# Message-passing graph network followed by a graph transformer layer with edge features

A Trainium2 kernel in raw Bass, and a series of changes to it. Each change is traced through the code, then its result is given.

The kernel runs as a chain of phases, each one `nc.Block()` with a separate instruction stream for SP, PE, ACT, DVE and GpSimd. In most phases the streams loop over blocks of 1024 node rows or pairs of 512-edge groups, with two buffers `b` that take turns. Explicit semaphores order producers, consumers and DMAs, and `gate` adds an increment of the issuing engine's own semaphore ahead of many DMAs. The engines meet at the end of every `Block`: `setup`, for example, clears `dst_stored` directly after the `Block` in which SP waits for it. Edge results are added into `g.sums` and `g.attn_sums` by indirect scatter-add DMAs that GpSimd issues one after another.

## The inputs

The reference program's inputs, by name, type and shape:

~~~text
x: float32 [50000, 128]
src: int32 [50000]
dst: int32 [50000]
edge_attr_128: float32 [50000, 128]
L0_gnn_Wm1: float32 [256, 256]
L0_gnn_bm1: float32 [256]
L0_gnn_Wm2: float32 [256, 128]
L0_gnn_bm2: float32 [128]
L0_gnn_Wn: float32 [256, 128]
L0_gnn_bn: float32 [128]
L1_gnn_WQ: float32 [128, 128]
L1_gnn_WK: float32 [128, 128]
L1_gnn_WV: float32 [128, 128]
L1_gnn_WE: float32 [128, 128]
L1_gnn_gamma1: float32 [128]
L1_gnn_beta1: float32 [128]
L1_gnn_gamma2: float32 [128]
L1_gnn_beta2: float32 [128]
L1_gnn_W1: float32 [128, 256]
L1_gnn_b1: float32 [256]
L1_gnn_W2: float32 [256, 128]
L1_gnn_b2: float32 [128]
~~~

## The kernel

This version passes the check below. Parts that the changes do not touch are left out, as marked.

~~~python
from contextlib import ExitStack
import concourse.bass as bass
from concourse import mybir
F32 = mybir.dt.float32
I32 = mybir.dt.int32
ALU = mybir.AluOpType
ACT = mybir.ActivationFunctionType
AX = mybir.AxisListType
P = 128
D = 128
ROWS = 8
BLOCK = P * ROWS
HALF = BLOCK // 2
TILES = 4
GROUP = P * TILES
HEADS = 8
DH = D // HEADS
AT = D + HEADS
LN_EPS = 1e-5
BN_EPS = 1e-5
ATTN_EPS = 1e-6
CLIP = 5.0
def rows_of(table, first, n=BLOCK, rows=ROWS):
    return table[bass.ds(first, n), :].rearrange("(p r) c -> p (r c)", r=rows)
def parts_of(n):
    whole = n - n % 16
    return [(a, b) for a, b in ((0, whole), (whole, n)) if b > a]
def gate(g, eng):
    eng.sem_inc(g.gates[eng.engine], 1)
class Graph:
    def __init__(self, nc, ctx, args):
        self.nc = nc
        self.__dict__.update(args)
        self.N = self.x.shape[0]
        self.E = self.src.shape[0]
        self.BLOCKS = -(-self.N // BLOCK)
        self.GROUPS = -(-self.E // GROUP)
        self.NP = self.BLOCKS * BLOCK
        self.EP = self.GROUPS * GROUP
# ... lines 40 to 45 left out
        def dram(name, shape, dt=F32):
            return nc.dram_tensor(name, shape, dt)
        self.gates = {eng.engine: ctx.enter_context(nc.semaphore(f"gate{n}"))
# ... lines 49 to 57 left out
        def sb(name, shape, dt=F32):
            return ctx.enter_context(nc.sbuf_tensor(name, shape, dt))
# ... lines 60 to 79 left out
def setup(g):
    nc = g.nc
    G = g.GROUPS
    with ExitStack() as ctx:
        def sb(name, shape, dt=F32):
            return ctx.enter_context(nc.sbuf_tensor(name, shape, dt))
        sems = []
        def sem(name):
            sems.append(nc.alloc_semaphore(name))
            return sems[-1]
# ... lines 90 to 93 left out
        bm2_wide = sb("bm2_wide", [P, P])
        ones = sb("ones", [P, P])
        edge_rows = sb("edge_rows", [P, 2, GROUP], I32)
        edge_rows_f = sb("edge_rows_f", [P, 2, GROUP])
        clipped = sb("clipped", [P, TILES, G])
        ps_edges = ctx.enter_context(nc.psum_tensor("ps_edges", [P, 2, TILES, P], F32))
        ps_turn = ctx.enter_context(nc.psum_tensor("ps_turn", [P, 512], F32))
        ps_fold = ctx.enter_context(nc.psum_tensor("ps_fold", [P, 512], F32))
        filled = sem("filled")
        ones_ready = sem("ones_ready")
        ident_ready = sem("ident_ready")
        ends_loaded = sem("ends_loaded")
        dst_stored = sem("dst_stored")
        weights_loaded = sem("weights_loaded")
        ends_converted = sem("ends_converted")
        ends_turned = sem("ends_turned")
        dst_clipped = sem("dst_clipped")
        rows_ready = sem("rows_ready")
        wm2_turned = sem("wm2_turned")
        fold_inputs = sem("fold_inputs")
        folded = sem("folded")
        fold_copied = sem("fold_copied")
        block = ctx.enter_context(nc.Block())
        def column(v):
            return v.rearrange("(a p) -> p a", p=P)
        loads = [
# ... lines 120 to 135 left out
            (g.gammas[:, 1:2], column(g.L1_gnn_gamma2)),
            (g.betas[:, 0:1], column(g.L1_gnn_beta1)),
            (g.betas[:, 1:2], column(g.L1_gnn_beta2)),
        ]
        @block.sync
        def _(sp):
            sp.wait_ge(filled, 2)
            whole = (G - 1) * GROUP
            for k, ends in enumerate((g.src, g.dst)):
                sp.dma_start(edge_rows[0:G - 1, k, :],
                             ends[0:whole].rearrange("(g e) -> g e", e=GROUP)).then_inc(ends_loaded, 16)
                sp.dma_start(edge_rows[G - 1:G, k, 0:g.TAIL_EDGES],
                             ends[whole:g.E].rearrange("(g e) -> g e", g=1)).then_inc(ends_loaded, 16)
            sp.dma_start(g.dst_padded[0:g.E], g.dst).then_inc(dst_stored, 16)
            if g.EP > g.E:
                sp.wait_ge(ends_loaded, 64)
                gate(g, sp)
                sp.dma_start(g.dst_padded[g.E:g.EP].rearrange("(a e) -> a e", a=1),
                             edge_rows[G - 1:G, 1, g.TAIL_EDGES:GROUP]).then_inc(dst_stored, 16)
            sp.wait_ge(dst_stored, 32 if g.EP > g.E else 16)
        @block.gpsimd
        def _(pool):
            pool.memset(ones[:, :], 1.0).then_inc(ones_ready, 1)
            pool.wait_ge(ones_ready, 1)
            pool.affine_select(out=g.ident[:, :], in_=ones[:, :], compare_op=ALU.is_equal, fill=0.0, base=0,
                               pattern=[[-1, P]], channel_multiplier=1).then_inc(ident_ready, 1)
        @block.scalar
        def _(act):
            for to, of in loads:
                act.dma_start(to, of, allow_slow_non_contiguous=True).then_inc(weights_loaded, 16)
            act.wait_ge(weights_loaded, 16 * len(loads))
            act.wait_ge(ones_ready, 1)
            act.activation(bm2_wide[:, :], ones[:, :], ACT.Copy, scale=bm2_col[:, 0:1]).then_inc(fold_inputs, 1)
            act.wait_ge(wm2_turned, 1)
            act.copy(Wm2_turned[:, :], ps_turn[:, 0:2 * D]).then_inc(fold_inputs, 1)
        @block.tensor
        def _(pe):
            pe.wait_ge(ident_ready, 1)
# ... lines 174 to 189 left out
        def _(dve):
            dve.memset(edge_rows[:, 0, :], 0).then_inc(filled, 1)
            dve.memset(edge_rows[:, 1, :], g.SPARE).then_inc(filled, 1)
            dve.memset(g.eps_col[:, :], LN_EPS)
            dve.memset(g.gather_rows[:, :, :], 0).then_inc(rows_ready, 1)
# ... lines 195 to 203 left out
            dve.wait_ge(dst_clipped, 1)
            dve.tensor_copy(by_tile[:, TILES:2 * TILES, :], clipped[:, :, :])
            dve.wait_ge(folded, 1)
            dve.tensor_copy(g.Wm2n_sb[:, :, :], ps_fold[:, 0:2 * D].rearrange("p (a n) -> p a n", a=2))
            dve.tensor_copy(g.bm2n_all[:, :], ps_fold[:, 2 * D:3 * D]).then_inc(fold_copied, 1)
    nc.clear_and_free_semaphores(sems)
    nc.all_engine_barrier()
def start_sums(g):
    nc = g.nc
    with ExitStack() as ctx:
        def sb(name, shape, dt=F32):
            return ctx.enter_context(nc.sbuf_tensor(name, shape, dt))
        sems = []
        def sem(name):
            sems.append(nc.alloc_semaphore(name))
            return sems[-1]
# ... lines 220 to 223 left out
        earlier = sb("earlier", [P, P])
        ones = sb("ones_a", [P, P])
        spare_i = sb("spare_i", [P, 1], I32)
        spare = sb("spare", [P, 1])
# ... lines 228 to 231 left out
        ps_turn = [ctx.enter_context(nc.psum_tensor(f"ps_turn_a{h}", [P, 512], F32)) for h in range(2)]
        ps_sum = [ctx.enter_context(nc.psum_tensor(f"ps_sum_a{h}", [P, 512], F32)) for h in range(2)]
        x_loaded = [sem(f"x_loaded{b}") for b in range(2)]
        x_turned = [sem(f"x_turned{h}") for h in range(2)]
        x_copied = [sem(f"x_copied{h}") for h in range(2)]
        projected = [sem(f"projected{h}") for h in range(2)]
        bias_added = [sem(f"bias_added{h}") for h in range(2)]
        sums_stored = [sem(f"sums_stored{b}") for b in range(2)]
        targets_loaded = [sem(f"targets_loaded{h}") for h in range(2)]
        counted = [sem(f"counted{h}") for h in range(2)]
        earlier_ready = sem("earlier_ready")
        spare_ready = sem("spare_ready")
        pieces = parts_of(g.TAIL_PARTS)
        block = ctx.enter_context(nc.Block())
        @block.sync
        def _(sp):
            def load(i, b, last=False):
                n = i * 2 + b
                sp.wait_ge(x_turned[1], i * 2)
                gate(g, sp)
                if last:
                    for a, z in pieces:
                        sp.dma_start(x_in[b][a:z, :], rows_of(g.x, n * BLOCK + a * ROWS, (z - a) * ROWS)
                                     ).then_inc(x_loaded[b], 16)
                else:
                    sp.dma_start(x_in[b][:, :], rows_of(g.x, n * BLOCK)).then_inc(x_loaded[b], 16)
                for h in range(2):
                    sp.wait_ge(counted[h], n)
                    gate(g, sp)
                    sp.dma_start(targets[h][:, :], g.dst_padded[bass.ds(n * BLOCK + h * GROUP, GROUP)]
                                 .partition_broadcast(P)).then_inc(targets_loaded[h], 16)
            with sp.Fori(0, g.BLOCKS // 2) as i:
                load(i, 0)
                load(i, 1)
            load(g.BLOCKS // 2, 0, last=True)
        @block.tensor
        def _(pe):
            def body(i, b, last=False):
                n = i * 2 + b
                pe.wait_ge(x_loaded[b], i * 16 + 16 * (len(pieces) if last else 1))
                for h in range(2):
                    pe.wait_ge(x_copied[h], n)
                    for r in range(4):
                        at = (4 * h + r) * D
                        mm = pe.transpose(ps_turn[h][:, r * P:(r + 1) * P], x_in[b][:, at:at + D], g.ident[:, :])
                    mm.then_inc(x_turned[h], 1)
                for h in range(2):
                    pe.wait_ge(x_copied[h], n + 1)
# ... lines 280 to 289 left out
        def _(act):
            def body(i, b):
                n = i * 2 + b
                for h in range(2):
                    act.wait_ge(x_turned[h], n + 1)
                    act.copy(turned[h][:, :], ps_turn[h][:, :]).then_inc(x_copied[h], 1)
            with act.Fori(0, g.BLOCKS // 2) as i:
                body(i, 0)
                body(i, 1)
            body(g.BLOCKS // 2, 0)
# ... lines 300 to 335 left out
        def _(pool):
            pool.memset(ones[:, :], 1.0).then_inc(earlier_ready, 1)
            pool.wait_ge(earlier_ready, 1)
            pool.affine_select(out=earlier[:, :], in_=ones[:, :], compare_op=ALU.is_gt, fill=0.0, base=0,
                               pattern=[[-1, P]], channel_multiplier=1).then_inc(earlier_ready, 1)
            pool.iota(spare_i[:, :], pattern=[[0, 1]], base=g.N, channel_multiplier=1).then_inc(earlier_ready, 1)
            def store(i, b):
                n = i * 2 + b
                for h in range(2):
                    pool.wait_ge(bias_added[h], n + 1)
                gate(g, pool)
                pool.dma_start(rows_of(g.sums, n * BLOCK), new_sums[b][:, :]).then_inc(sums_stored[b], 16)
            with pool.Fori(0, g.BLOCKS // 2) as i:
                store(i, 0)
                store(i, 1)
            store(g.BLOCKS // 2, 0)
            for b in range(2):
                pool.wait_ge(sums_stored[b], 16 * ((g.BLOCKS + 1 - b) // 2))
    nc.clear_and_free_semaphores(sems)
    nc.all_engine_barrier()
def update_nodes(g, s, k):
    nc = g.nc
    n0 = k * g.BLOCKS
    slot0 = [k * ((g.BLOCKS + 1 - b) // 2) for b in range(2)]
    with ExitStack() as ctx:
        def sb(name, shape):
            return ctx.enter_context(nc.sbuf_tensor(f"{name}_u{k}", shape, F32))
# ... lines 363 to 366 left out
        ps_turn = [ctx.enter_context(nc.psum_tensor(f"ps_turn_u{k}{h}", [P, 512], F32)) for h in range(2)]
        ps_sum = [ctx.enter_context(nc.psum_tensor(f"ps_sum_u{k}{h}", [P, 512], F32)) for h in range(2)]
        block = ctx.enter_context(nc.Block())
        def over_blocks(eng, body):
            with eng.Fori(0, g.BLOCKS // 2) as i:
                body(i * 2, i, 0)
                body(i * 2 + 1, i, 1)
            body(g.BLOCKS - 1, g.BLOCKS // 2, 0)
        @block.sync
        def _(sp):
            def load(n, i, b):
                sp.wait_ge(s["rectified"][b], i + slot0[b])
                gate(g, sp)
                sp.dma_start(sums_in[b][:, :], rows_of(g.sums, n * BLOCK)).then_inc(s["sums_loaded"][b], 16)
            over_blocks(sp, load)
        @block.scalar
        def _(act):
            def body(n, i, b):
                act.wait_ge(s["sums_loaded"][b], (i + slot0[b]) * 16 + 16)
                act.wait_ge(s["h_stored"][b], (i + slot0[b]) * 16)
                act.activation(h_out[b][:, :], sums_in[b][:, :], ACT.Relu).then_inc(s["rectified"][b], 1)
                for h in range(2):
                    act.wait_ge(s["h_turned"][h], n + n0 + 1)
                    act.copy(turned[h][:, :], ps_turn[h][:, :]).then_inc(s["h_copied"][h], 1)
            over_blocks(act, body)
# ... lines 392 to 410 left out
        def _(dve):
            def body(n, i, b):
                for h in range(2):
                    dve.wait_ge(s["h_projected"][h], n + n0 + 1)
                    dve.wait_ge(s["sums_stored"][b], (i + slot0[b]) * 16)
                    dve.tensor_tensor(
                        new_sums[b][:, h * HALF:(h + 1) * HALF].rearrange("p (r c) -> p r c", c=D),
                        ps_sum[h][:, :].rearrange("p (r c) -> p r c", c=D),
                        g.bn_all[:, :].unsqueeze(1).broadcast_to([P, 4, D]), ALU.add).then_inc(s["sum_ready"][h], 1)
            over_blocks(dve, body)
        @block.gpsimd
        def _(pool):
            def store(n, i, b):
                pool.wait_ge(s["rectified"][b], i + slot0[b] + 1)
                gate(g, pool)
                pool.dma_start(rows_of(g.h_table, n * BLOCK), h_out[b][:, :]).then_inc(s["h_stored"][b], 16)
                for h in range(2):
                    pool.wait_ge(s["sum_ready"][h], n + n0 + 1)
                gate(g, pool)
                pool.dma_start(rows_of(g.sums, n * BLOCK), new_sums[b][:, :]).then_inc(s["sums_stored"][b], 16)
            over_blocks(pool, store)
            for b in range(2):
                done = 16 * (slot0[b] + (g.BLOCKS + 1 - b) // 2)
                pool.wait_ge(s["h_stored"][b], done)
                pool.wait_ge(s["sums_stored"][b], done)
def gather_and_scatter(g, s, pool, runs, gathers, scatter, n_pairs):
    def rows(table, index):
        return dict(in_=table, in_offset=bass.IndirectOffsetOnAxis(ap=index, axis=0))
    def gather(b, j):
        for into, table, index in gathers(b, j):
            pool.indirect_dma_start(out=into, out_offset=None, **rows(table, index)).then_inc(s["gathered"][b], 16)
    def scatter_tile(i, b, j):
        if j:
            pool.wait_ge(s["scattered"][b], (i + runs) * 16 * TILES + 16 * j)
        else:
            pool.wait_ge(s["scattered"][1 - b], (i + runs + b) * 16 * TILES)
        gate(g, pool)
        table, index, rows_in = scatter(b, j)
        pool.indirect_dma_start(out=table, out_offset=bass.IndirectOffsetOnAxis(ap=index, axis=0),
                                in_=rows_in, in_offset=None, compute_op=ALU.add).then_inc(s["scattered"][b], 16)
    def step(i, with_scatter):
        for b in range(2):
            pool.wait_ge(s["numbers_ready"][b], i + runs + runs // n_pairs + 1)
            gate(g, pool)
            for j in range(TILES):
                gather(b, j)
                if with_scatter:
                    if j == 0:
                        pool.wait_ge(s["result_ready"][b], i + runs)
                        gate(g, pool)
                    scatter_tile(i - 1, b, j)
    step(0, False)
    with pool.Fori(1, n_pairs) as i:
        step(i, True)
    for b in range(2):
        pool.wait_ge(s["result_ready"][b], n_pairs + runs)
        gate(g, pool)
        for j in range(TILES):
            scatter_tile(n_pairs - 1, b, j)
    for b in range(2):
        pool.wait_ge(s["scattered"][b], 16 * TILES * (n_pairs + runs))
def pass_messages(g, s, k, table, zeros=None):
    nc = g.nc
    PAIRS = g.GROUPS // 2
    runs = k * PAIRS
    with ExitStack() as ctx:
        def sb(name, shape, dt=F32):
            return ctx.enter_context(nc.sbuf_tensor(f"{name}_m{k}", shape, dt))
        def ps(name):
            return ctx.enter_context(nc.psum_tensor(f"{name}_m{k}", [P, 512], F32))
# ... lines 481 to 495 left out
        def _(pool):
            gather_and_scatter(
                g, s, pool, runs,
                lambda b, j: [(gathered[b][e][:, j, :], table, numbers[b][:, e * TILES + j:e * TILES + j + 1])
                              for e in range(2)],
                lambda b, j: (g.sums[:, :], targets_to[b][:, j:j + 1], result[b][:, j, :]), PAIRS)
        @block.sync
        def _(sp):
            with sp.Fori(0, PAIRS) as i:
                for b in range(2):
                    sp.wait_ge(s["same_ready"][b], i + runs)
                    gate(g, sp)
                    sp.dma_start(targets[b][:, :], g.dst_padded[bass.ds(i * 2 * GROUP + b * GROUP, GROUP)]
                                 .partition_broadcast(P)).then_inc(s["targets_loaded"][b], 16)
                    if zeros is not None:
                        sp.dma_start(rows_of(g.attn_sums, i * 2 * GROUP + b * GROUP, GROUP, TILES),
                                     zeros).then_inc(s["zeros_stored"], 16)
            if zeros is not None:
                sp.wait_ge(s["zeros_stored"], 16 * g.GROUPS)
        @block.tensor
        def _(pe):
            with pe.Fori(0, PAIRS) as i:
                for b in range(2):
# ... lines 519 to 534 left out
                    for m in range(2):
                        pe.wait_ge(s["hidden_ready"][m], n + 1)
                    pe.wait_ge(s["messages_ready"], n)
                    for j in range(TILES):
                        for m in range(2):
                            mm = pe.matmul(ps_msg[:, j * D:(j + 1) * D], hidden[m][:, j * P:(j + 1) * P],
                                           g.Wm2n_sb[:, m, :], start=(m == 0), stop=(m == 1))
                    mm.then_inc(s["messages_summed"], 1)
                    pe.wait_ge(s["messages_ready"], n + 1)
                    pe.wait_ge(s["same_ready"][b], i + runs + 1)
                    pe.wait_ge(s["result_ready"][1 - b], i + runs + b)
                    for j in range(TILES):
                        mm = pe.matmul(ps_sum[:, j * D:(j + 1) * D], same[b][:, j, :], messages[:, j, :],
                                       start=True, stop=True)
                    mm.then_inc(s["combined"], 1)
        @block.scalar
        def _(act):
            for b in range(2):
                act.copy(numbers[b][:, :], g.gather_rows[:, b, :]).then_inc(s["numbers_ready"][b], 1)
            with act.Fori(0, PAIRS) as i:
                for b in range(2):
# ... lines 556 to 565 left out
                    act.copy(targets_to[b][:, :], g.scatter_rows[:, bass.ds(i * 2 + b, 1), :]
                             .rearrange("p a t -> p (a t)"))
                    act.wait_ge(s["combined"], n + 1)
                    act.copy(result[b][:, :, :].rearrange("p j c -> p (j c)"),
                             ps_sum[:, :]).then_inc(s["result_ready"][b], 1)
        @block.vector
        def _(dve):
            with dve.Fori(0, PAIRS) as i:
                for b in range(2):
# ... lines 575 to 584 left out
                    dve.tensor_scalar(hidden[1][:, :], ps_hidden[1][:, :], g.bm1_col[:, 1:2], 0.0, ALU.add,
                                      ALU.max).then_inc(s["hidden_ready"][1], 1)
                    dve.wait_ge(s["messages_summed"], n + 1)
                    dve.tensor_tensor(messages[:, :, :], ps_msg[:, :].rearrange("p (j c) -> p j c", c=D),
                                      g.bm2n_all[:, :].unsqueeze(1).broadcast_to([P, TILES, D]),
                                      ALU.add).then_inc(s["messages_ready"], 1)
def over_blocks(g, eng, body):
    with eng.Fori(0, g.BLOCKS // 2) as i:
        body(i * 2, i, 0, False)
        body(i * 2 + 1, i, 1, False)
    body(g.BLOCKS - 1, g.BLOCKS // 2, 0, True)
# ... lines 596 to 612 left out
def finish_messages(g, s):
    nc = g.nc
    with ExitStack() as ctx:
        def sb(name, shape, dt=F32):
            return ctx.enter_context(nc.sbuf_tensor(f"{name}_f", shape, dt))
        def ps(name, n=512):
            return ctx.enter_context(nc.psum_tensor(f"{name}_f", [P, n], F32))
# ... lines 620 to 635 left out
        def _(sp):
            def load(n, i, b, last):
                sp.wait_ge(s["residual_added"], i * 2)
                gate(g, sp)
                sp.dma_start(sums_in[b][:, :], rows_of(g.sums, n * BLOCK)).then_inc(s["sums_loaded"][b], 16)
                for a, z in pieces if last else [(0, P)]:
                    sp.dma_start(x_in[b][a:z, :], rows_of(g.x, n * BLOCK + a * ROWS, (z - a) * ROWS)
                                 ).then_inc(s["x_loaded"][b], 16)
            over_blocks(g, sp, load)
        @block.vector
        def _(dve):
            def body(n, i, b, last):
                dve.wait_ge(s["sums_loaded"][b], i * 16 + 16)
                dve.wait_ge(s["x_loaded"][b], i * 16 + 16 * (len(pieces) if last else 1))
                dve.wait_ge(s["normed"], n)
                dve.scalar_tensor_tensor(out=total[:, :], in0=sums_in[b][:, :], scalar=0.0, in1=x_in[b][:, :],
                                         op0=ALU.max, op1=ALU.add).then_inc(s["residual_added"], 1)
                dve.wait_ge(s["x1_stored"][b], i * 16)
                dve.wait_ge(s["q_copied"][1], i * 2)
                layer_norm(g, dve, s, total, stats, moments, inverse, x1[b], n)
            over_blocks(g, dve, body)
# ... lines 657 to 678 left out
        def _(act):
            def body(n, i, b, last):
                act.wait_ge(s["row_moments"], n + 1)
                act.activation(inverse[:, :, :], moments[:, :, 1:2], ACT.Sqrt,
                               bias=g.eps_col[:, 0:1]).then_inc(s["rooted"], 1)
                for h in range(2):
                    act.wait_ge(s["x1_turned"][h], n + 1)
                    act.copy(turned[h][:, :], ps_turn[h][:, :]).then_inc(s["x1_copied"][h], 1)
                for h in range(2):
                    act.wait_ge(s["qkv_ready"][h], n + 1)
                    act.wait_ge(s["q_stored"][b], i * 16)
                    act.copy(q_out[b][:, h * HALF:(h + 1) * HALF], ps_q[h][:, :]).then_inc(s["q_copied"][h], 1)
                    act.wait_ge(s["kv_stored"][b], i * 16)
                    act.copy(kv_out[b][:, h * BLOCK:(h + 1) * BLOCK], ps_kv[h][:, :]).then_inc(s["kv_copied"][h], 1)
            over_blocks(g, act, body)
        @block.gpsimd
        def _(pool):
            def store(n, i, b, last):
                pool.wait_ge(s["normed"], n + 1)
                gate(g, pool)
                pool.dma_start(rows_of(g.x1_table, n * BLOCK), x1[b][:, :]).then_inc(s["x1_stored"][b], 16)
                for h in range(2):
                    pool.wait_ge(s["kv_copied"][h], n + 1)
                gate(g, pool)
                pool.dma_start(rows_of(g.q_table, n * BLOCK), q_out[b][:, :]).then_inc(s["q_stored"][b], 16)
                pool.dma_start(rows_of(g.kv_table, n * BLOCK), kv_out[b][:, :]).then_inc(s["kv_stored"][b], 16)
# ... lines 705 to 709 left out
def attend(g, s):
    nc = g.nc
    PAIRS = g.GROUPS // 2
    with ExitStack() as ctx:
        def sb(name, shape, dt=F32):
            return ctx.enter_context(nc.sbuf_tensor(f"{name}_t", shape, dt))
        def ps(name, n=512):
            return ctx.enter_context(nc.psum_tensor(f"{name}_t", [P, n], F32))
# ... lines 718 to 737 left out
        def _(pool):
            gather_and_scatter(
                g, s, pool, 0,
                lambda b, j: [(kv_in[b][:, j, :], g.kv_table[:, :], numbers[b][:, j:j + 1]),
                              (q_in[b][:, j, :], g.q_table[:, :], numbers[b][:, TILES + j:TILES + j + 1])],
                lambda b, j: (g.attn_sums[:, :], targets_to[b][:, j:j + 1], result[b][:, j, :]), PAIRS)
        @block.sync
        def _(sp):
            def load(i, b, last=False):
                n = i * 2 + b
                sp.wait_ge(s["same_ready"][b], i)
                gate(g, sp)
                sp.dma_start(targets[b][:, :], g.dst_padded[bass.ds(n * GROUP, GROUP)]
                             .partition_broadcast(P)).then_inc(s["targets_loaded"][b], 16)
                sp.wait_ge(s["edges_turned"], i * 2)
                gate(g, sp)
                count = g.TAIL_EDGES if last else GROUP
                sp.dma_start(edges_in[b][0:count // TILES, :, :].rearrange("p j c -> p (j c)"),
                             rows_of(g.edge_attr_128, n * GROUP, count, TILES)).then_inc(s["edges_loaded"][b], 16)
            with sp.Fori(0, PAIRS - 1) as i:
                load(i, 0)
                load(i, 1)
            load(PAIRS - 1, 0)
            load(PAIRS - 1, 1, last=True)
        @block.tensor
        def _(pe):
            with pe.Fori(0, PAIRS) as i:
                for b in range(2):
# ... lines 766 to 780 left out
                    for j in range(TILES):
                        at = (j % 2) * AT
                        mm = pe.matmul(ps_sum[j // 2][:, at:at + AT], same[b][:, j, :], messages[:, j, :],
                                       start=True, stop=True)
                    mm.then_inc(s["combined"], 1)
        @block.scalar
        def _(act):
            for b in range(2):
                act.copy(numbers[b][:, :], g.gather_rows[:, b, :]).then_inc(s["numbers_ready"][b], 1)
            with act.Fori(0, PAIRS) as i:
                for b in range(2):
# ... lines 792 to 794 left out
                    act.wait_ge(s["clipped"], n + 1)
                    act.wait_ge(s["combined"], n)
                    act.activation(messages[:, :, D:AT], clipped[:, :].rearrange("p (j h) -> p j h", h=HEADS),
                                   ACT.Exp).then_inc(s["weights_ready"], 1)
                    act.wait_ge(s["values_weighted"], n + 1)
                    act.copy(numbers[b][:, :], g.gather_rows[:, bass.ds(i * 2 + (b + 2), 1), :]
                             .rearrange("p a t -> p (a t)")).then_inc(s["numbers_ready"][b], 1)
                    act.wait_ge(s["scattered"][b], i * 16 * TILES)
                    act.copy(targets_to[b][:, :], g.scatter_rows[:, bass.ds(i * 2 + b, 1), :]
                             .rearrange("p a t -> p (a t)"))
                    act.wait_ge(s["combined"], n + 1)
                    for u in range(2):
                        last = act.copy(result[b][:, 2 * u:2 * u + 2, :].rearrange("p j c -> p (j c)"),
# ... lines 808 to 810 left out
        def _(dve):
            with dve.Fori(0, PAIRS) as i:
                for b in range(2):
# ... lines 814 to 822 left out
                    dve.tensor_tensor(qk[:, :, :], q_in[b][:, :, :], kv_in[b][:, :, 0:D],
                                      ALU.mult).then_inc(s["multiplied"], 1)
                    dve.wait_ge(s["multiplied"], n + 1)
                    dve.wait_ge(s["edges_projected"], n + 1)
                    dve.wait_ge(s["scored"], n)
                    dve.tensor_tensor(qke[:, :, :], qk[:, :, :], ps_edge[:, :].rearrange("p (j c) -> p j c", c=D),
                                      ALU.mult).then_inc(s["edges_used"], 1)
                    dve.wait_ge(s["edges_used"], n + 1)
                    dve.wait_ge(s["scaled"], n)
                    dve.tensor_reduce(score[:, :], qke[:, :, :].rearrange("p j (h c) -> p (j h) c", h=HEADS),
                                      AX.X, ALU.add).then_inc(s["scored"], 1)
                    dve.wait_ge(s["scored"], n + 1)
                    dve.wait_ge(s["clipped"], n)
                    dve.tensor_scalar(low[:, :], score[:, :], DH ** -0.5, CLIP, ALU.mult,
                                      ALU.min).then_inc(s["scaled"], 1)
                    dve.wait_ge(s["scaled"], n + 1)
                    dve.wait_ge(s["weights_ready"], n)
                    dve.tensor_scalar(clipped[:, :], low[:, :], -CLIP, None, ALU.max).then_inc(s["clipped"], 1)
                    dve.wait_ge(s["weights_ready"], n + 1)
                    dve.tensor_tensor(
                        messages[:, :, 0:D].rearrange("p j (h c) -> p j h c", h=HEADS),
# ... lines 844 to 851 left out
def finish_attention(g, s):
    nc = g.nc
    with ExitStack() as ctx:
        def sb(name, shape, dt=F32):
            return ctx.enter_context(nc.sbuf_tensor(f"{name}_y", shape, dt))
# ... lines 857 to 863 left out
        ps_turn = [ctx.enter_context(nc.psum_tensor(f"ps_turn_y{h}", [P, 512], F32)) for h in range(2)]
        block = ctx.enter_context(nc.Block())
        @block.sync
        def _(sp):
            def load(n, i, b, last):
                sp.wait_ge(s["y_summed"], i * 2)
                gate(g, sp)
                sp.dma_start(sums_in[b][:, :], rows_of(g.attn_sums, n * BLOCK)).then_inc(s["sums_loaded"][b], 16)
                sp.dma_start(x1_in[b][:, :], rows_of(g.x1_table, n * BLOCK)).then_inc(s["x1_loaded"][b], 16)
            over_blocks(g, sp, load)
# ... lines 874 to 898 left out
        def _(pe):
            def body(n, i, b, last):
                pe.wait_ge(s["y_summed"], n + 1)
                for h in range(2):
                    pe.wait_ge(s["y_copied"][h], n)
                    for r in range(4):
                        at = (4 * h + r) * D
                        mm = pe.transpose(ps_turn[h][:, r * P:(r + 1) * P], y[:, at:at + D], g.ident[:, :])
                    mm.then_inc(s["y_turned"][h], 1)
            over_blocks(g, pe, body)
        @block.scalar
        def _(act):
            def body(n, i, b, last):
                for h in range(2):
                    act.wait_ge(s["y_turned"][h], n + 1)
                    act.wait_ge(s["y_stored"][b], i * 16)
                    act.wait_ge(s["measured"], i * 4)
                    act.copy(turned[b][:, h * HALF:(h + 1) * HALF], ps_turn[h][:, :]).then_inc(s["y_copied"][h], 1)
            over_blocks(g, act, body)
        @block.gpsimd
        def _(pool):
            def store(n, i, b, last):
                for h in range(2):
                    pool.wait_ge(s["y_copied"][h], n + 1)
                gate(g, pool)
                pool.dma_start(g.turned_table[bass.ds(n * P, P), :], turned[b][:, :]).then_inc(s["y_stored"][b], 16)
            over_blocks(g, pool, store)
            for b in range(2):
                pool.wait_ge(s["y_stored"][b], 16 * ((g.BLOCKS + 1 - b) // 2))
def batch_norm_coefficients(g, dve, act, s, which, moments, scale, shift):
    if act is not None:
# ... lines 930 to 942 left out
def feed_forward(g, s):
    nc = g.nc
    with ExitStack() as ctx:
        def sb(name, shape, dt=F32):
            return ctx.enter_context(nc.sbuf_tensor(f"{name}_z", shape, dt))
        def ps(name):
            return ctx.enter_context(nc.psum_tensor(f"{name}_z", [P, 512], F32))
# ... lines 950 to 957 left out
        ps_out = [ps(f"ps_out{h}") for h in range(2)]
        block = ctx.enter_context(nc.Block())
        @block.sync
        def _(sp):
            def load(n, i, b, last):
                sp.wait_ge(s["y_normed"][b], i)
                gate(g, sp)
                sp.dma_start(y_in[b][:, :], g.turned_table[bass.ds(n * P, P), :]).then_inc(s["y_loaded"][b], 16)
            over_blocks(g, sp, load)
        @block.scalar
        def _(act):
            batch_norm_coefficients(g, None, act, s, 0, moments, scale, shift)
            act.wait_ge(s["bn_step"], 6)
            def body(n, i, b, last):
                act.wait_ge(s["y_loaded"][b], i * 16 + 16)
                act.wait_ge(s["z_measured"], i * 4)
                act.activation(h_in[b][:, :], y_in[b][:, :], ACT.Identity, bias=shift[:, 0:1],
                               scale=scale[:, 0:1]).then_inc(s["y_normed"][b], 1)
                for h in range(2):
                    act.wait_ge(s["ff_hidden"][h], n + 1)
                    act.activation(hidden[h][0][:, :], ps_hidden[h][0][:, :], ACT.Relu,
                                   bias=g.b1_col[:, 0:1]).then_inc(s["ff_rectified0"][h], 1)
            over_blocks(g, act, body)
# ... lines 981 to 1018 left out
            over_blocks(g, dve, body)
        @block.gpsimd
        def _(pool):
            def store(n, i, b, last):
                for h in range(2):
                    pool.wait_ge(s["z_ready"][h], n + 1)
                gate(g, pool)
                pool.dma_start(g.turned_table[bass.ds(n * P, P), :], z[b][:, :]).then_inc(s["z_stored"][b], 16)
            over_blocks(g, pool, store)
            for b in range(2):
                pool.wait_ge(s["z_stored"][b], 16 * ((g.BLOCKS + 1 - b) // 2))
def finish_output(g, s):
    nc = g.nc
    with ExitStack() as ctx:
        def sb(name, shape, dt=F32):
            return ctx.enter_context(nc.sbuf_tensor(f"{name}_o", shape, dt))
# ... lines 1035 to 1045 left out
        ps_turn = [ctx.enter_context(nc.psum_tensor(f"ps_turn_o{h}", [P, 512], F32)) for h in range(2)]
        pieces = parts_of(g.TAIL_PARTS)
        block = ctx.enter_context(nc.Block())
        @block.sync
        def _(sp):
            def load(n, i, b, last):
                sp.wait_ge(s["z_normed"][b], i)
                gate(g, sp)
                sp.dma_start(z_in[b][:, :], g.turned_table[bass.ds(n * P, P), :]).then_inc(s["z_loaded"][b], 16)
                sp.wait_ge(s["residual_added"], i * 2)
                gate(g, sp)
                sp.dma_start(x1_in[b][:, :], rows_of(g.x1_table, n * BLOCK)).then_inc(s["x1_loaded"][b], 16)
            over_blocks(g, sp, load)
        @block.scalar
        def _(act):
            batch_norm_coefficients(g, None, act, s, 1, moments, scale, shift)
            act.wait_ge(s["bn_step"], 6)
            def norm(b, i):
                act.wait_ge(s["z_loaded"][b], i * 16 + 16)
                act.wait_ge(s["residual_added"], i * 2)
                act.activation(normed[b][:, :], z_in[b][:, :], ACT.Identity, bias=shift[:, 0:1],
                               scale=scale[:, 0:1]).then_inc(s["z_normed"][b], 1)
            def body(n, i, b, last):
                norm(b, i)
                act.wait_ge(s["row_moments"], n + 1)
                act.activation(inverse[:, :, :], row_moments[:, :, 1:2], ACT.Sqrt,
                               bias=g.eps_col[:, 0:1]).then_inc(s["rooted"], 1)
            over_blocks(g, act, body)
        @block.tensor
        def _(pe):
            def body(n, i, b, last):
                pe.wait_ge(s["z_normed"][b], i + 1)
                pe.wait_ge(s["residual_added"], n)
                for h in range(2):
                    for r in range(4):
                        at = (4 * h + r) * D
                        mm = pe.transpose(ps_turn[h][:, r * D:(r + 1) * D], normed[b][:, at:at + D], g.ident[:, :])
                mm.then_inc(s["z_turned"], 1)
            over_blocks(g, pe, body)
        @block.vector
        def _(dve):
            batch_norm_coefficients(g, dve, None, s, 1, moments, scale, shift)
            def body(n, i, b, last):
                dve.wait_ge(s["z_turned"], n + 1)
                dve.wait_ge(s["x1_loaded"][b], i * 16 + 16)
                dve.wait_ge(s["normed"], n)
                for h in range(2):
                    cols = slice(h * HALF, (h + 1) * HALF)
                    add = dve.tensor_tensor(total[:, cols], ps_turn[h][:, :], x1_in[b][:, cols], ALU.add)
                add.then_inc(s["residual_added"], 1)
                dve.wait_ge(s["out_stored"][b], i * 16)
                layer_norm(g, dve, s, total, stats, row_moments, inverse, rows_out[b], n)
            over_blocks(g, dve, body)
        @block.gpsimd
        def _(pool):
            def store(n, i, b, last):
                pool.wait_ge(s["normed"], n + 1)
                gate(g, pool)
                for a, z in pieces if last else [(0, P)]:
                    pool.dma_start(rows_of(g.out, n * BLOCK + a * ROWS, (z - a) * ROWS), rows_out[b][a:z, :]
                                   ).then_inc(s["out_stored"][b], 16)
            over_blocks(g, pool, store)
            pool.wait_ge(s["out_stored"][0], 16 * (g.BLOCKS // 2 + len(pieces)))
            pool.wait_ge(s["out_stored"][1], 16 * (g.BLOCKS // 2))
def gnn_then_transformer(nc, **args):
    with ExitStack() as ctx:
        g = Graph(nc, ctx, args)
        def sems(prefix, pairs="", singles=""):
            made = {n: [ctx.enter_context(nc.semaphore(f"{prefix}_{n}{b}")) for b in range(2)] for n in pairs.split()}
            return made | {n: ctx.enter_context(nc.semaphore(f"{prefix}_{n}")) for n in singles.split()}
        setup(g)
        start_sums(g)
        messages = sems("m", "gathered scattered numbers_ready result_ready same_ready targets_loaded turn_copied "
                             "ends_turned hidden_ready hidden_summed",
                        "messages_ready messages_summed combined zeros_stored")
        nodes = sems("u", "rectified sums_loaded h_stored h_turned h_copied sum_ready h_projected sums_stored")
        with nc.sbuf_tensor("zeros", [P, TILES * AT], F32) as zeros:
            with nc.Block() as block:
                @block.vector
                def _(dve):
                    dve.memset(zeros[:, :], 0.0)
# ... lines 1127 to 1129 left out
            pass_messages(g, messages, k, g.h_table[:, :])
        finish_messages(g, sems("f", "sums_loaded x_loaded x1_stored x1_copied x1_turned q_copied kv_copied "
                                     "qkv_ready q_stored kv_stored",
                                "residual_added row_stats row_moments rooted inverted normed"))
        attend(g, sems("t", "gathered scattered numbers_ready result_ready same_ready targets_loaded edges_loaded",
                       "edges_turned edges_copied edges_used edges_projected values_weighted combined clipped "
                       "weights_ready multiplied scored scaled"))
        finish_attention(g, sems("y", "sums_loaded x1_loaded y_turned y_copied y_stored",
                                 "y_summed mean_ready weights_summed inverted measured"))
        feed_forward(g, sems("z", "y_loaded y_normed ff_hidden ff_rectified0 ff_rectified1 z_ready ff_out z_stored",
                             "bn_step z_measured"))
        finish_output(g, sems("o", "z_loaded x1_loaded z_normed out_stored",
                              "bn_step z_turned residual_added row_stats row_moments rooted inverted normed"))
_INS = ['x', 'src', 'dst', 'edge_attr_128', 'L0_gnn_Wm1', 'L0_gnn_bm1', 'L0_gnn_Wm2', 'L0_gnn_bm2', 'L0_gnn_Wn',
        'L0_gnn_bn', 'L1_gnn_WQ', 'L1_gnn_WK', 'L1_gnn_WV', 'L1_gnn_WE', 'L1_gnn_gamma1', 'L1_gnn_beta1',
        'L1_gnn_gamma2', 'L1_gnn_beta2', 'L1_gnn_W1', 'L1_gnn_b1', 'L1_gnn_W2', 'L1_gnn_b2']
def kernel(**inputs):
    import numpy as _np
# ... lines 1148 to 1152 left out
    for name in _INS:
        a = _np.ascontiguousarray(inputs[name])
        arrays[f"in_{name}_dram"] = a
        args[name] = nc.dram_tensor(f"in_{name}_dram", a.shape, _mybir.dt.from_np(a.dtype),
                                    kind="ExternalInput").ap()
    args["out"] = nc.dram_tensor("out_dram", inputs["x"].shape, _mybir.dt.float32, kind="ExternalOutput").ap()
# ... lines 1159 to 1162 left out
~~~

## The check

Each version is built for the chip and then run in the instruction-level simulator with its race detector on. The run must end, and the outputs must be finite and agree with the reference within bounds. A version can fail by a data race (a PSUM bank conflict among them), a semaphore race, a deadlock, NaN or inf, wrong values, a read of memory that it has not written, or a refusal by the build. The simulator fills memory that was never written with NaN and refuses most reads of bytes that still belong to an earlier tile.

## Change 1, to the kernel above

~~~diff
--- before.py
+++ after.py
@@ -207,7 +207,6 @@
             dve.tensor_copy(g.Wm2n_sb[:, :, :], ps_fold[:, 0:2 * D].rearrange("p (a n) -> p a n", a=2))
             dve.tensor_copy(g.bm2n_all[:, :], ps_fold[:, 2 * D:3 * D]).then_inc(fold_copied, 1)
     nc.clear_and_free_semaphores(sems)
-    nc.all_engine_barrier()
 def start_sums(g):
     nc = g.nc
     with ExitStack() as ctx:
@@ -247,8 +246,7 @@
         def _(sp):
             def load(i, b, last=False):
                 n = i * 2 + b
-                sp.wait_ge(x_turned[1], i * 2)
-                gate(g, sp)
+                sp.wait_ge(x_turned[1], n if b else n)
                 if last:
                     for a, z in pieces:
                         sp.dma_start(x_in[b][a:z, :], rows_of(g.x, n * BLOCK + a * ROWS, (z - a) * ROWS)
@@ -257,7 +255,6 @@
                     sp.dma_start(x_in[b][:, :], rows_of(g.x, n * BLOCK)).then_inc(x_loaded[b], 16)
                 for h in range(2):
                     sp.wait_ge(counted[h], n)
-                    gate(g, sp)
                     sp.dma_start(targets[h][:, :], g.dst_padded[bass.ds(n * BLOCK + h * GROUP, GROUP)]
                                  .partition_broadcast(P)).then_inc(targets_loaded[h], 16)
             with sp.Fori(0, g.BLOCKS // 2) as i:
~~~

The change removes the all-engine barrier at the end of `setup`, makes each `load` in `start_sums` wait for `x_turned[1]` at `n`, and drops the `gate` calls before its DMAs. Two things are to be checked: whether no engine uses a semaphore or buffer of `start_sums` while another still needs `setup`'s, and whether the `x_turned` and `counted` waits alone hold the DMAs into `x_in` and `targets`.

`setup` takes its semaphores with `nc.alloc_semaphore(name)`, `filled` first. After its `Block` has ended, `nc.clear_and_free_semaphores(sems)` zeroes them and returns their numbers. `start_sums` allocates in the same way, `x_loaded0` first, so that name can get a returned number. The end of the `Block` lies ahead of the clear and covers `setup`'s buffers, but only `nc.all_engine_barrier()` stood behind the clear.

SP enters `load(0, 0)` with n = 0. Its wait for `x_turned[1]` at 0 holds nothing back, and it issues the `x_in[0]` load, which adds 16 to `x_loaded[0]`. No wait connects that DMA with the clear of the same number.

At the second place, `x_turned[1]` rises once per block and `x_in[b]` last held block n - 2, so a count of n - 1 is enough and `n` is stricter. The `counted[h]` wait keeps its value, and `gate` only increments. These waits hold. If the clear lands after some of the 16 increments, they are lost, and PE's first wait for 16 on `x_loaded[0]` is never met.

Verdict: it fails with a semaphore race.

Result: the version failed with a semaphore race.

~~~text
SemaphoreRace: SP (I-165) increments semaphore 103:x_loaded0 from 0 to 16 but is not ordered after Pool (I-147), which cleared it: on hardware the increment may land before that and be discarded.
~~~

## Change 2, to the kernel above

~~~diff
--- before.py
+++ after.py
@@ -343,7 +343,6 @@
                 n = i * 2 + b
                 for h in range(2):
                     pool.wait_ge(bias_added[h], n + 1)
-                gate(g, pool)
                 pool.dma_start(rows_of(g.sums, n * BLOCK), new_sums[b][:, :]).then_inc(sums_stored[b], 16)
             with pool.Fori(0, g.BLOCKS // 2) as i:
                 store(i, 0)
@@ -352,7 +351,6 @@
             for b in range(2):
                 pool.wait_ge(sums_stored[b], 16 * ((g.BLOCKS + 1 - b) // 2))
     nc.clear_and_free_semaphores(sems)
-    nc.all_engine_barrier()
 def update_nodes(g, s, k):
     nc = g.nc
     n0 = k * g.BLOCKS
@@ -376,7 +374,6 @@
         def _(sp):
             def load(n, i, b):
                 sp.wait_ge(s["rectified"][b], i + slot0[b])
-                gate(g, sp)
                 sp.dma_start(sums_in[b][:, :], rows_of(g.sums, n * BLOCK)).then_inc(s["sums_loaded"][b], 16)
             over_blocks(sp, load)
         @block.scalar
@@ -422,7 +419,6 @@
         def _(pool):
             def store(n, i, b):
                 pool.wait_ge(s["rectified"][b], i + slot0[b] + 1)
-                gate(g, pool)
                 pool.dma_start(rows_of(g.h_table, n * BLOCK), h_out[b][:, :]).then_inc(s["h_stored"][b], 16)
                 for h in range(2):
                     pool.wait_ge(s["sum_ready"][h], n + n0 + 1)
@@ -920,7 +916,6 @@
             def store(n, i, b, last):
                 for h in range(2):
                     pool.wait_ge(s["y_copied"][h], n + 1)
-                gate(g, pool)
                 pool.dma_start(g.turned_table[bass.ds(n * P, P), :], turned[b][:, :]).then_inc(s["y_stored"][b], 16)
             over_blocks(g, pool, store)
             for b in range(2):
@@ -961,7 +956,6 @@
         def _(sp):
             def load(n, i, b, last):
                 sp.wait_ge(s["y_normed"][b], i)
-                gate(g, sp)
                 sp.dma_start(y_in[b][:, :], g.turned_table[bass.ds(n * P, P), :]).then_inc(s["y_loaded"][b], 16)
             over_blocks(g, sp, load)
         @block.scalar
@@ -1022,7 +1016,6 @@
             def store(n, i, b, last):
                 for h in range(2):
                     pool.wait_ge(s["z_ready"][h], n + 1)
-                gate(g, pool)
                 pool.dma_start(g.turned_table[bass.ds(n * P, P), :], z[b][:, :]).then_inc(s["z_stored"][b], 16)
             over_blocks(g, pool, store)
             for b in range(2):
~~~

The change removes the all-engine barrier that ends `start_sums` and the `gate` calls before several DMAs in `start_sums`, `update_nodes`, `finish_attention` and `feed_forward`. Two things are to be checked: whether each of those DMAs still starts only after the wait printed above it, and whether the semaphores cleared and freed by `start_sums` are out of use on every engine before later code runs.

Each removed call is `eng.sem_inc(g.gates[eng.engine], 1)`, an increment by the engine that issues the DMA. The waits stay: `bias_added[h]`, `y_copied[h]` and `z_ready[h]` at n + 1 for both h, `rectified[b]` at `i + slot0[b]` for the load and one more for the `h_table` store, `y_normed[b]` at i. Each stands on its DMA's own queue. The Trainium skill's page "DMA: Bandwidth & Descriptors" says that a semaphore wait happens on the issuing sequencer before dispatch, so every DMA remains behind its wait.

In `start_sums`, GpSimd's last waits ask `sums_stored[b]` for `16 * ((g.BLOCKS + 1 - b) // 2)`, which is 16 for every store of that slot. The engines then meet at the end of the `Block`, so the clear finds no wait or store pending.

The freed numbers can go to `messages` and `nodes`. Before a phase uses those, the `zeros` `Block` runs, and its body is one `dve.memset` without an increment. The engine that carries out the clear reaches the end of that `Block` after it, and all engines meet there, so later increments follow the clear.

Verdict: it passes the check.

Result: the version passed the check.

## Change 3, to the kernel above

~~~diff
--- before.py
+++ after.py
@@ -100,7 +100,6 @@
         ps_turn = ctx.enter_context(nc.psum_tensor("ps_turn", [P, 512], F32))
         ps_fold = ctx.enter_context(nc.psum_tensor("ps_fold", [P, 512], F32))
         filled = sem("filled")
-        ones_ready = sem("ones_ready")
         ident_ready = sem("ident_ready")
         ends_loaded = sem("ends_loaded")
         dst_stored = sem("dst_stored")
@@ -149,14 +148,13 @@
             sp.dma_start(g.dst_padded[0:g.E], g.dst).then_inc(dst_stored, 16)
             if g.EP > g.E:
                 sp.wait_ge(ends_loaded, 64)
-                gate(g, sp)
                 sp.dma_start(g.dst_padded[g.E:g.EP].rearrange("(a e) -> a e", a=1),
                              edge_rows[G - 1:G, 1, g.TAIL_EDGES:GROUP]).then_inc(dst_stored, 16)
             sp.wait_ge(dst_stored, 32 if g.EP > g.E else 16)
         @block.gpsimd
         def _(pool):
-            pool.memset(ones[:, :], 1.0).then_inc(ones_ready, 1)
-            pool.wait_ge(ones_ready, 1)
+            pool.memset(ones[:, :], 1.0).then_inc(filled, 1)
+            pool.wait_ge(filled, 3)
             pool.affine_select(out=g.ident[:, :], in_=ones[:, :], compare_op=ALU.is_equal, fill=0.0, base=0,
                                pattern=[[-1, P]], channel_multiplier=1).then_inc(ident_ready, 1)
         @block.scalar
@@ -164,7 +162,7 @@
             for to, of in loads:
                 act.dma_start(to, of, allow_slow_non_contiguous=True).then_inc(weights_loaded, 16)
             act.wait_ge(weights_loaded, 16 * len(loads))
-            act.wait_ge(ones_ready, 1)
+            act.wait_ge(filled, 3)
             act.activation(bm2_wide[:, :], ones[:, :], ACT.Copy, scale=bm2_col[:, 0:1]).then_inc(fold_inputs, 1)
             act.wait_ge(wm2_turned, 1)
             act.copy(Wm2_turned[:, :], ps_turn[:, 0:2 * D]).then_inc(fold_inputs, 1)
~~~

The change drops `ones_ready`, lets the memset of `ones` raise `filled` with waits for 3, and removes the `gate` before the tail store to `dst_padded`. Two things are to be checked: whether `sp.wait_ge(filled, 2)` passes only after both memsets of `edge_rows` have finished, and whether the tail store reads `edge_rows` only after `ends_loaded` reaches 64.

Three instructions now raise `filled` by 1: DVE's `dve.memset(edge_rows[:, 0, :], 0)`, DVE's `dve.memset(edge_rows[:, 1, :], g.SPARE)` and GpSimd's `pool.memset(ones[:, :], 1.0)`. GpSimd and DVE run unordered against each other. The waits for 3 on GpSimd and ACT need all three. `sp.wait_ge(filled, 2)` needs any two: both of DVE's memsets, or the memset of `ones` and the first of DVE's. In the second case SP passes while `edge_rows[:, 1, :]` is still being filled, so the value 2 no longer names the memsets it stood for.

At the tail store, four loads add 16 each to `ends_loaded`, so 64 means that all have landed, and the sequencer holds the store for it without `gate`. The store reads `edge_rows[G - 1:G, 1, g.TAIL_EDGES:GROUP]`, however. The loads write only `0:g.TAIL_EDGES` of that row, so those bytes come from the second memset and depend on `filled`.

SP's wait can therefore pass early. The `dst` loads then race the memset, which can overwrite edge ends with `g.SPARE`, and the tail store can read unfilled words.

Verdict: it fails with a semaphore race.

Result: the version failed with a semaphore race.

~~~text
SemaphoreRace: SP (I-53) waits for semaphore $103 filled >= 2, which can be met by Pool (I-63) (incremented it to 1), DVE (I-113) (incremented it to 2) and also by DVE (I-113) (incremented it to 2), DVE (I-114) (incremented it to 3): on hardware the wait may pass after either.
~~~
